# A change to a kernel

A Trainium2 kernel in raw Bass. Each change is traced through the code before it is run; then its result is given, and at the end why.

## The inputs

From the reference program:

~~~python
kernel_name = 'mk_flamingo_gated_d2_seqx_r8_4fc3f5'
~~~

The reference program's inputs, by name, type and shape:

~~~text
x: float32 [16, 128, 128]
ctx_1024: float32 [16, 120, 128]
g_xattn: float32 [2]
g_ffn: float32 [2]
L0_xattn_Wq: float32 [128, 128]
L0_xattn_bq: float32 [128]
L0_xattn_Wk: float32 [128, 128]
L0_xattn_bk: float32 [128]
L0_xattn_Wv: float32 [128, 128]
L0_xattn_bv: float32 [128]
L0_xattn_Wo: float32 [128, 128]
L0_xattn_bo: float32 [128]
L0_ffn_norm_scale: float32 [128]
L0_ffn_wg: float32 [128, 16]
L0_ffn_bg: float32 [16]
L0_ffn_w1: float32 [16, 128, 256]
L0_ffn_b1: float32 [16, 256]
L0_ffn_w2: float32 [16, 128, 128]
L0_ffn_b2: float32 [16, 128]
L1_xattn_Wq: float32 [128, 128]
L1_xattn_bq: float32 [128]
L1_xattn_Wk: float32 [128, 128]
L1_xattn_bk: float32 [128]
L1_xattn_Wv: float32 [128, 128]
L1_xattn_bv: float32 [128]
L1_ffn_W_exp: float32 [128, 512]
L1_ffn_b_exp: float32 [512]
L1_ffn_up_weights: float32 [9, 256, 2, 2]
L1_ffn_up_bias: float32 [512]
L1_ffn_down_weights: float32 [9, 256, 2, 2]
L1_ffn_W_con: float32 [512, 128]
L1_ffn_b_con: float32 [128]
L1_ffn_down_bias: float32 [128]
~~~

## The kernel

This version passes the check below. Parts that the changes do not touch are left out, as marked.

~~~python
from contextlib import ExitStack
import numpy as np
import concourse.bass as bass
from concourse import mybir
F32 = mybir.dt.float32
F32R = mybir.dt.float32r
ALU = mybir.AluOpType
ACT = mybir.ActivationFunctionType
AX = mybir.AxisListType
P = 128
GB = 4
LIMIT = 7.0
ALPHA = 1.702
EPS = 1e-5
GELU_LIMIT = float(LIMIT / (1.0 + np.exp(-ALPHA * LIMIT)))
class Own:
    def __init__(self, eng, sem):
        self.eng, self.sem, self.n, self.base = eng, sem, 0, 0
    def then_wait(self, ins):
        ins.then_inc(self.sem, 1)
        self.n += 1
        self.eng.wait_ge(self.sem, self.base + self.n)
    def mark(self, ins):
        ins.then_inc(self.sem, 1)
        self.n += 1
    def wait(self):
        self.eng.wait_ge(self.sem, self.base + self.n)
def flamingo_layers(nc, a, out):
    NT, NB, D = a["x"].shape
    M = a["ctx_1024"].shape[2]
    E = a["L0_ffn_wg"].shape[1]
    HD = 8
    H = D // HD
    HG = 4
    HR = H // HG
    G = NB // GB
    GT = GB * NT
    HID = a["L1_ffn_W_exp"].shape[1] * P
    HC = HID // P
    BLK = 16
    NBLK = P // BLK
    LOW, HIGH = HC * BLK, HC * NBLK
    NLOW, NHIGH = 4, 3
    assert 2 ** NLOW == BLK and 2 ** NHIGH == NBLK and HC == 4
    MAX_ROW, ZERO_ROW = 3, 7
    LAG, XT_AT, LG_AT, CX_AT, CQ_AT, CS_AT, EXP_AT, CP_AT, CV_AT, GT_AT = 3, 2, 3, 8, 9, 10, 11, 12, 13, 10
    NORM4 = 8
    HALF = NB // 2
    SCALE = HD ** -0.5
    assert NT == P and D == P and H == HG * HR
    with ExitStack() as ctx:
        def sb(name, shape, dt=F32):
            return ctx.enter_context(nc.sbuf_tensor(name, shape, dt))
        def sem(name):
            return ctx.enter_context(nc.semaphore(name))
        x_sb = sb("x_sb", [P, NB, D])
        xr = sb("xr", [P, NB, D])
        v_all = sb("v_all", [M, NB, 2 * D])
        v1_all = v_all[:, :, D:2 * D]
        k1_all = sb("k1_all", [P, NB * M])
        ks = sb("ks", [P, 2, HR, GB * M])
        w1_hi = sb("w1_hi", [P, E, 2, P], F32R)
        w1_lo = sb("w1_lo", [P, E, 2, P], F32R)
        w2_sb = x_sb
        stats = sb("stats", [P, NB, 6])
        mean = sb("mean", [P, NB])
        rr = sb("rr", [P, 2, NB])
        rstd, rms = rr[:, 0, :], rr[:, 1, :]
        warm = sb("warm", [P, 2])
        rings = sb("rings", [P, 7, 2, GT])
        ident = sb("ident", [P, P])
        which = sb("which", [P, 32])
        NG = 4
        gates = sb("gates", [P, NG, GT])
        NW = 7
        wt = sb("wt", [P, NW, P])
        WK0, WV0, WV1, WK1, WQ0, WO0, WQ1 = range(NW)
        rows = sb("rows", [P, 5 * D + 4 + E])
        bcast = rows[:, 0:5 * D].rearrange("p (i d) -> p i d", i=5)
        graw, bg_bc = rows[:, 5 * D:5 * D + 4], rows[:, 5 * D + 4:5 * D + 4 + E]
        BV0, BV1, BO, BC, BD = range(5)
# ... lines 82 to 93 left out
        xn = sb("xn", [P, GB, D])
# ... lines 95 to 118 left out
        gate_rows = nc.dram_tensor("gate_rows", [2, E, GT], F32, kind="Internal").ap()
# ... lines 120 to 125 left out
        xo = wide[:, 1, :].rearrange("p (b d) -> p b d", b=GB)
# ... lines 127 to 142 left out
        UP_L, UP_H, DN_L, DN_H, W_T, HALFWAY, TWO, ONE = range(8)
        def chunk(i, c):
            return mats[:, i, c * P:(c + 1) * P]
# ... lines 146 to 161 left out
        bank = [ctx.enter_context(nc.psum_tensor(f"bank{i}", [P, 512], F32)) for i in range(8)]
        SB, PK, PQ, TP, PO = bank[0:4], bank[4], bank[5], bank[6], bank[7]
        OF = (2, 3, 0, 1)
        def score_bank(b, n):
            return bank[(HG * b + n) % 3]
        def turned_bank(b, gg):
            return bank[3 + (HG * b + gg) % 3]
        names = """ld_x0 ld_x1 ld_x2 ld_x3 ld_wa ld_wb ld_kb ld_small ld_w2 ld_moe ld_exp ld_con ld_fly ctx_ld0 ctx_ld1 ctx_ld2 ctx_ld3 id_rdy consts qs_zero ks_fill
            tanh_rdy xr_rdy xn_rdy xn_turned bvb_rdy bo_mm v1_rdy xnt_rdy
            k0_mm kt_rdy k1_mm k1_rdy v_mm v_rdy q_mm qt_rdy ks_ld0 ks_ld1 qs_ld0 qs_ld1
            s_mm nt_rdy nt_turned mxr_rdy mx_ld0 mx_ld1 bo_rdy st_mm exp_rdy v_st pv_mm ot_rdy ot_turned on_rdy on_turned ont_rdy o_mm x1_rdy
            w1_split b1_rdy
            m_xn m_turned m_xnt m_xh m_xl m_lg_mm m_lgd m_exp m_gf m_g_turned gt_st m_gt m_ha m_hb m_gate0 m_gate1 m_gate2 m_gate3 m_sg m_eb m_eq
            m_ec m_s m_y m_ys m_ys_turned m_x2 c_xn c_turned c_xnt c_q c_qt c_s c_max c_exp c_p_turned c_pt c_pv c_x3
            ln2_var ln2_pow x1_st c_st c_rs x3_st d_rs m_xo m_cmp m_ties d_xn d_bias d_turned d_xnt d_h d_g d_o d_x4 d_out dve_own pool_own bw_ld0 bw_ld1
            sums_rdy up_mats up_mm1 up_ev1 up_mm2 up_ev2 ub_mm1 ub_ev1 ub_mm2 ub_rdy up_crossed up_turned wup_rdy
            dn_crossed dn_mm1 dn_ev1 dn_mm2 wd_rdy upb_rdy""".split()
        s = {n: sem(n) for n in names}
        CH = (SB[1], SB[3], PQ, SB[2], PO)
        def need(eng, name, value):
            if not isinstance(value, int) or value > 0:
                eng.wait_ge(s[name], value)
        def pipelined(eng, body):
            for g in range(G):
                body(g)
        def first(g):
            return isinstance(g, int) and g == 0
        def last(g):
            return isinstance(g, int) and g == G - 1
        def high(g):
            return xhl[:, :, :].rearrange("p s c -> p (s c)")[:, bass.ds((g % 2) * 2 * GT, GT)]
        def low(g):
            return xhl[:, :, :].rearrange("p s c -> p (s c)")[:, bass.ds((g % 2) * 2 * GT + GT, GT)]
        def stack_k(eng, g):
            eng.dma_start(ks[0:P:4, g % 2, :, :], kt_row[:, g, :]).then_inc(s[f"ks_ld{g % 2}"], 16)
        def stack_q(eng, g):
            eng.dma_start(qs[0:P:4, g % 2, :, :], q_rows[g]).then_inc(s[f"qs_ld{g % 2}"], 16)
        block = ctx.enter_context(nc.Block())
        @block.sync
        def _(sp):
            def rows_in(g):
                sp.dma_start(x_sb[:, g * GB:(g + 1) * GB, :],
                             a["x"][:, g * GB:(g + 1) * GB, :]).then_inc(s[f"ld_x{g}"], 16)
# ... lines 205 to 229 left out
            def stack_max(b):
                sp.wait_ge(s["mxr_rdy"], b + 1)
                sp.dma_start(qs[MAX_ROW:P:32, (b // GB) % 2, :, b % GB * P:(b % GB + 1) * P], mxr[:, b % 2, :]
                             ).then_inc(s[f"mx_ld{b % 2}"], 16)
# ... lines 234 to 255 left out
            for g in range(G + 1):
                seqs = slice(g * GB, (g + 1) * GB) if g < G - 1 else slice((g + G - 1) * 2, (g + G) * 2)
                sp.wait_ge(s["d_x4"], g + 1)
                sp.dma_start(out[:, seqs, :], xr[:, seqs, :]).then_inc(s["d_out"], 16)
            sp.wait_ge(s["d_out"], 16 * (G + 1))
        @block.gpsimd
        def _(pool):
# ... lines 263 to 268 left out
            NQ = E // 4
            def fetch(n):
                if n < NQ:
                    src = a["L0_ffn_w1"][:, 4 * n:4 * n + 4, :, :]
                    dst = bw[:, n % 2, :].rearrange("p (e t c) -> p e t c", e=4, t=2)
                    pool.dma_start(dst, src).then_inc(s[f"bw_ld{n % 2}"], 16)
            def fetched(n):
                pool.wait_ge(s[f"bw_ld{n % 2}"], 16 * (n // 2 + 1))
            def inverse_root(k, n, both, at=0):
                pool.wait_ge(s["ln2_var"], k)
                j = 2 if both else 1
                pool.tensor_tensor(cs[:, 1, 0:j, at:at + n], cs[:, 0, 0:j, at:at + n],
                                   minus_half[:, 0:1].unsqueeze(2).to_broadcast([P, j, n]), ALU.pow
                                   ).then_inc(s["ln2_pow"], 1)
            def swapped(t, width, S):
                v = t[:, 0:width]
                return bass.AP(tensor=v.tensor, offset=v.offset + S,
                               ap=[v.ap[0], [2 * S, width // (2 * S)], [-S, 2], [1, S]])
            def paired(t, width, S):
                v = t[:, 0:width]
                return bass.AP(tensor=v.tensor, offset=v.offset,
                               ap=[v.ap[0], [2 * S, width // (2 * S)], [S, 2], [1, S]])
            def straight(dst, w, src):
                own.mark(pool.tensor_tensor(dst, w, src, ALU.mult))
            def crossed(dst, w, src, S, width):
                own.mark(pool.tensor_tensor(paired(dst, width, S), paired(w, width, S), swapped(src, width, S), ALU.mult))
            def summed(dst, a_, b_):
                own.wait()
                own.then_wait(pool.tensor_tensor(dst, a_, b_, ALU.add))
            inverse_root(1, GB, False)
            pool.wait_ge(s["ld_kb"], 16)
            pool.tensor_copy(bvb[:, :], bcol[:, CV0:CV0 + 1].to_broadcast([P, P])).then_inc(s["bvb_rdy"], 1)
            inverse_root(2, NB - GB, False)
            pool.memset(qs[:, 1, :, :], 0.0).then_inc(s["qs_zero"], 1)
# ... lines 303 to 306 left out
            pool.wait_ge(s["consts"], 1)
            pool.tensor_scalar(b1c[:, :], b1_in[:, 1, :], 1.0, None, ALU.add).then_inc(s["b1_rdy"], 1)
            def compact(src, first, stages, width):
                step = 2 * width
                for k, S in enumerate(stages):
                    w = flies[:, first + k * step:first + (k + 1) * step]
                    straight(blocks[:, 2, 0:width], w[:, 0:width], src)
                    crossed(blocks[:, 3, :], w[:, width:step], src, S, width)
                    src = blocks[:, k % 2, 0:width]
                    summed(src, blocks[:, 2, 0:width], blocks[:, 3, 0:width])
                return src
            def spread_low(m, src):
                return pool.tensor_tensor(
                    mats[:, m, :].rearrange("p (c b j) -> p c b j", c=HC, b=NBLK),
                    src.rearrange("p (c j) -> p c j", c=HC).unsqueeze(2).to_broadcast([P, HC, NBLK, BLK]),
                    of_block.unsqueeze(1).unsqueeze(3).to_broadcast([P, HC, NBLK, BLK]), ALU.mult)
            def spread_high(m, src):
                return pool.tensor_tensor(
                    mats[:, m, :].rearrange("p (c b j) -> p c b j", c=HC, b=NBLK),
                    src.rearrange("p (c b) -> p c b", c=HC).unsqueeze(3).to_broadcast([P, HC, NBLK, BLK]),
                    in_block.unsqueeze(1).unsqueeze(1).to_broadcast([P, HC, NBLK, BLK]), ALU.mult)
            def across(x, w, S):
                one, two = mats[:, ONE, :], mats[:, TWO, :]
                own.mark(pool.tensor_tensor(one.rearrange("p (c d) -> p c d", c=HC), x.rearrange("p (c d) -> p c d", c=HC),
                                            w[:, 0, :].unsqueeze(2).to_broadcast([P, HC, P]), ALU.mult))
                other = bass.AP(tensor=x.tensor, offset=x.offset + S * P,
                                ap=[x.ap[0]] + ([[2 * P, 2], [-P, 2], [1, P]] if S == 1 else [[-2 * P, 2], [P, 2], [1, P]]))
                own.then_wait(pool.tensor_tensor(two.rearrange("p (a b d) -> p a b d", a=2, b=2), other,
                                                 w[:, 1, :].rearrange("p (a b) -> p a b", a=2).unsqueeze(3).to_broadcast([P, 2, 2, P]), ALU.mult))
                return pool.tensor_tensor(x, one, two, ALU.add)
# ... lines 337 to 348 left out
            def split(q):
                fetched(q)
                src = bw[:, q % 2, :].rearrange("p (e t c) -> p e t c", e=4, t=2)
                hi, lo = w1_hi[:, 4 * q:4 * q + 4, :, :], w1_lo[:, 4 * q:4 * q + 4, :, :]
                own.then_wait(pool.tensor_copy(hi, src))
                ins = pool.tensor_tensor(lo, src, hi.bitcast(F32), ALU.subtract)
                ins.then_inc(s["w1_split"], 1)
                pool.wait_ge(s["w1_split"], q + 1)
                fetch(q + 2)
# ... lines 358 to 360 left out
            for g in range(G):
                rows_ = slice(g * GB, (g + 1) * GB)
                pool.tensor_tensor(xr[:, rows_, :], x_sb[:, rows_, :],
                                   bcast[:, BO, :].unsqueeze(1).to_broadcast([P, GB, D]), ALU.add).then_inc(s["xr_rdy"], 1)
            own.then_wait(pool.tensor_tensor(bcd[:, :], bcast[:, BC, :], bcast[:, BD, :], ALU.add))
            own.then_wait(pool.tensor_scalar(bcd[:, :], bcd[:, :], tg[:, 3:4], None, ALU.mult))
            own.then_wait(spread_high(DN_H, compact(ones_high[:, :], L2 + H2, (4, 2, 1), HIGH)))
            own.then_wait(spread_low(DN_L, compact(ones_low[:, :], L2 + 2 * H2, (8, 4, 2, 1), LOW)))
# ... lines 369 to 378 left out
            def up_bias_stages():
                pool.wait_ge(s["ub_rdy"], 1)
                for k in range(2):
                    src, w = ubx[:, k, :], ubw2[:, k, :, :]
                    straight(blocks[:, 2, 0:HC], w[:, 0, :], src)
                    crossed(ubx[:, 2, :], w[:, 1, :], src, 2 ** k, HC)
                    summed(ubx[:, (k + 1) % 2, :], blocks[:, 2, 0:HC], ubx[:, 2, :])
                pool.tensor_tensor(upb[:, :], ubx[:, 0, :], up_bias, ALU.add).then_inc(s["upb_rdy"], 1)
            def values1(g):
                seqs = slice(g * GB, (g + 1) * GB)
                pool.wait_ge(s["v_rdy"], 2 * G)
                pool.tensor_tensor(v1_all[:, seqs, :], v1_all[:, seqs, :],
                                   bcast[0:M, BV1, :].unsqueeze(1).to_broadcast([M, GB, D]), ALU.add).then_inc(s["v1_rdy"], 1)
            up_bias_stages()
            for i in range(G):
                values1(i)
            def norm_scales(stat, mean_, scales, n, both=False):
                j = 2 if both else 1
                d, v = pcs[:, 0, 0, 0:n], pcs[:, 1, 0, 0:n]
                var, root, sq = (pcs[:, i, 0:j, 0:n] for i in (2, 3, 4))
                own.mark(pool.tensor_tensor(mean_, stat[:, :, 1], stat[:, :, 4], ALU.add))
                own.mark(pool.tensor_tensor(d, stat[:, :, 1], stat[:, :, 4], ALU.subtract))
                own.then_wait(pool.tensor_tensor(v, stat[:, :, 2], stat[:, :, 5], ALU.add))
                own.mark(pool.tensor_scalar(mean_, mean_, 0.5, None, ALU.mult))
                own.mark(pool.tensor_scalar(d, d, 0.5, None, ALU.mult))
                own.then_wait(pool.tensor_scalar(v, v, 1.0 / D, EPS, ALU.mult, ALU.add))
                own.then_wait(pool.tensor_tensor(d, d, d, ALU.mult))
                own.then_wait(pool.tensor_tensor(var[:, 0, :], d, v, ALU.add))
                if both:
                    own.then_wait(pool.tensor_scalar(var[:, 1, :], var[:, 0, :], 1.0 + EPS, -EPS, ALU.mult, ALU.add))
                own.then_wait(pool.tensor_tensor(root, var, minus_half[:, 0:1].unsqueeze(2).to_broadcast([P, j, n]), ALU.pow))
                own.then_wait(pool.tensor_tensor(sq, root, root, ALU.mult))
                own.then_wait(pool.tensor_tensor(sq, sq, var, ALU.mult))
                own.then_wait(pool.tensor_scalar(sq, sq, -0.5, 1.5, ALU.mult, ALU.add))
                return pool.tensor_tensor(scales, root, sq, ALU.mult)
            def scaled_rows(dst, g, scales):
                rows_ = slice(g * GB, (g + 1) * GB)
                own.then_wait(pool.tensor_tensor(dst, xr[:, rows_, :],
                                                 mean[:, rows_].unsqueeze(2).to_broadcast([P, GB, D]), ALU.subtract))
                return pool.tensor_tensor(dst, dst, scales[:, rows_].unsqueeze(2).to_broadcast([P, GB, D]), ALU.mult)
            def norm2(half):
                b = slice(half * HALF, (half + 1) * HALF)
                pool.wait_ge(s["x1_st"], (half + 1) * HALF)
                own.then_wait(norm_scales(stats[:, b, :], mean[:, b], rr[:, :, b], HALF, True))
            def attn1_scales(g):
                pool.wait_ge(s["c_st"], g + 1)
                norm_scales(cst, cmean[:, :], crstd[:, :].unsqueeze(1), GB).then_inc(s["c_rs"], 1)
            def remainders(g):
                pool.wait_ge(s["m_xh"], g + 1)
                pool.tensor_tensor(low(g), xnt[:, :], high(g).bitcast(F32), ALU.subtract).then_inc(s["m_xl"], 1)
            def norm_rows(g):
                pool.wait_ge(s["x1_rdy"], (g + 1) * GB)
                need(pool, "m_turned", g)
                scaled_rows(xn[:, :, :], g, rms).then_inc(s["m_xn"], 1)
            def rows_again(g):
                need(pool, "c_turned", g)
                scaled_rows(xo, g, rstd).then_inc(s["m_xo"], 1)
            def router_ties(g):
                pool.wait_ge(s["m_cmp"], g)
                src = 3
                for k, step in enumerate((1, 2, 4, 8)):
                    dst = 4 + k % 2
                    own.mark(pool.tensor_copy(gw[:, dst, :, 0:step], gw[:, src, :, 0:step]))
                    ins = pool.tensor_tensor(gw[:, dst, :, step:E], gw[:, src, :, step:E],
                                             gw[:, src, :, 0:E - step], ALU.add)
                    if step < 8:
                        own.then_wait(ins)
                    src = dst
                ins.then_inc(s["m_ties"], 1)
            def with_biases(g):
                pool.wait_ge(s["d_xn"], g + 1)
                rows_ = xr[:, g * GB:(g + 1) * GB, :]
                pool.tensor_tensor(rows_, rows_, bcd[:, :].unsqueeze(1).to_broadcast([P, GB, D]), ALU.add
                                   ).then_inc(s["d_bias"], 1)
            def mixture(g):
                if first(g):
                    router_ties(1)
                    pool.wait_ge(s["m_gf"], 2)
                    remainders(1)
                    norm2(1)
                    norm_rows(2)
                else:
                    rows_again(g - 1)
                    if not last(g):
                        remainders(g + 1)
                    attn1_scales(g - 1)
                    if not last(g):
                        router_ties(g + 1)
                        pool.wait_ge(s["m_gf"], g + 2)
                    if g + 2 < G:
                        norm_rows(g + 2)
                    if last(g):
                        pool.wait_ge(s["x3_st"], G - 2)
                        norm_scales(stats[:, 0:2 * GB, :], mean[:, 0:2 * GB], rr[:, 0:1, 0:2 * GB], 2 * GB
                                    ).then_inc(s["d_rs"], 1)
                        rows_again(g)
                        with_biases(0)
                        with_biases(1)
            norm2(0)
            norm_rows(0)
            remainders(0)
            pool.wait_ge(s["m_gf"], 1)
            norm_rows(1)
            pipelined(pool, mixture)
            inverse_root(3, GB, False, GB)
            inverse_root(4, GB, False)
            with_biases(2)
            inverse_root(5, GB, False)
            with_biases(3)
        @block.scalar
        def _(act):
            def context_in(g):
                act.dma_start(ctx_t[:, g, :].rearrange("p (b m) -> p b m", b=GB),
                              a["ctx_1024"][:, g * GB:(g + 1) * GB, :]).then_inc(s[f"ctx_ld{g}"], 16)
            context_in(0)
# ... lines 494 to 498 left out
            def keys0(g):
                act.wait_ge(s["k0_mm"], g + 1)
                act.activation(kt_row[:, g, :], bank[4][:, 0:GB * M], ACT.Identity,
                               bias=bcol[:, CK0:CK0 + 1]).then_inc(s["kt_rdy"], 1)
            def keys1(g):
                act.wait_ge(s["k1_mm"], g + 1)
                act.activation(k1_all[:, g * GB * M:(g + 1) * GB * M], bank[5][:, 0:GB * M], ACT.Identity,
                               bias=bcol[:, CK1:CK1 + 1]).then_inc(s["k1_rdy"], 1)
            def both_values(g):
                for half in range(2):
                    b = g * GB + 2 * half
                    act.wait_ge(s["v_mm"], 2 * g + half + 1)
                    act.activation(v_all[:, b:b + 2, :], bank[6 + half][0:M, :].rearrange("p (u d) -> p u d", u=2),
                                   ACT.Copy).then_inc(s["v_rdy"], 1)
            def rows_t(g):
                act.wait_ge(s["xn_turned"], g + 1)
                if g >= 1:
                    act.wait_ge(s["q_mm"], g)
                act.activation(xnt[:, :], bank[3][:, :], ACT.Copy).then_inc(s["xnt_rdy"], 1)
            def queries(g):
                act.wait_ge(s["q_mm"], g + 1)
                act.activation(q_rows[g], bank[2][:, :], ACT.Identity,
                               bias=bcol[:, CQ0:CQ0 + 1]).then_inc(s["qt_rdy"], 1)
            act.wait_ge(s["ld_kb"], 16)
            for g in range(2):
# ... lines 524 to 542 left out
            def spread_values(b):
                act.wait_ge(s["v_rdy"], b // 2 + 1)
                if b >= 2:
                    act.wait_ge(s["pv_mm"], b - 1)
                for i in range(2):
                    ins = act.activation(
                        vst[:, b % 2, :, :].rearrange("p (x i) c -> p x i c", i=2)[:, :, i, 16 * i:16 * i + HD],
                        v_all[:, b, 0:D].rearrange("p (x i d) -> p x i d", i=2, d=HD)[:, :, i, :], ACT.Copy)
                ins.then_inc(s["v_st"], 1)
            def exps(b, gg):
                n = b * HG + gg
                act.wait_ge(s["st_mm"], n + 1)
                act.activation(prob[b % 2][:, gg, :], turned_bank(b, gg)[0:M, :], ACT.Exp, scale=SCALE).then_inc(s["exp_rdy"], 1)
            def heads_out(b):
                act.wait_ge(s["pv_mm"], b + 1)
                act.activation(ot[:, :], PO[:, 0:2 * P], ACT.Copy).then_inc(s["ot_rdy"], 1)
            def turned_max(b):
                act.wait_ge(s["nt_turned"], b + 1)
                need(act, f"mx_ld{b % 2}", 16 * (b // 2))
                act.activation(mxr[:, b % 2, :], TP[0:HG * HR, 0:P], ACT.Copy).then_inc(s["mxr_rdy"], 1)
            def attn_t(b):
                act.wait_ge(s["on_turned"], b + 1)
                act.activation(ont[:, :], TP[:, 0:P], ACT.Copy).then_inc(s["ont_rdy"], 1)
            def normed_t(g):
                act.wait_ge(s["m_turned"], g + 1)
                need(act, "m_xl", g)
                act.activation(xnt[:, :], (SB[0] if first(g) else PQ)[:, :], ACT.Copy, scale=bcol[:, CNS:CNS + 1]
                               ).then_inc(s["m_xnt"], 1)
            def high_t(g):
                act.wait_ge(s["m_xnt"], g + 1)
                act.activation(high(g), xnt[:, :], ACT.Copy).then_inc(s["m_xh"], 1)
            def router_exp(g):
                act.wait_ge(s["m_lgd"], g + 1)
                act.activation(gw[:, 1, :, :], gw[:, 0, :, :], ACT.Exp).then_inc(s["m_exp"], 1)
            def gates_t(g):
                act.wait_ge(s["m_g_turned"], g + 1)
                need(act, "gt_st", 16 * (g - 1))
                need(act, "m_y", (g - 2) * E + 1)
                act.activation(gt[:, g % 2, :], (SB[0] if first(g) else PO)[0:E, :], ACT.Copy).then_inc(s["m_gt"], 1)
                act.wait_ge(s["m_gt"], g + 1)
                need(act, "m_eq", (g - 1) * E)
                act.dma_start(gate_rows[g % 2, :, :], gt[:, g % 2, :]).then_inc(s["gt_st"], 16)
            def taken(mm, dst, src, done):
                act.wait_ge(s[mm], 1)
                act.activation(dst, src, ACT.Copy).then_inc(s[done], 1)
            act.wait_ge(s["consts"], 1)
            turned_max(0)
# ... lines 590 to 592 left out
            for b in range(NB + 2):
# ... lines 594 to 605 left out
                if b == NB:
                    gates_t(0)
                    taken("dn_mm2", wdn_flat, SB[1][:, :], "wd_rdy")
                if 0 <= b - 1 < NB:
                    heads_out(b - 1)
                if b == NB - 2:
                    normed_t(0)
                if 0 <= b - 2:
                    attn_t(b - 2)
                if b < NB:
                    exps(b, 2)
                    exps(b, 3)
                if b == NB - 2:
                    high_t(0)
                    taken("dn_mm1", mats[:, HALFWAY, :], SB[1][:, :], "dn_ev1")
                if b + 1 < NB:
                    spread_values(b + 1)
            def attn1_xt(g):
                act.wait_ge(s["c_turned"], g + 1)
                act.activation(xct, TP[:, :], ACT.Copy).then_inc(s["c_xnt"], 1)
            def attn1_qt(g):
                act.wait_ge(s["c_q"], g + 1)
                act.activation(qt, TP[:, :], ACT.Identity, bias=bcol[:, CQ1:CQ1 + 1]).then_inc(s["c_qt"], 1)
            def attn1_exp(g):
                act.wait_ge(s["c_max"], g + 1)
                for u in range(GB):
                    act.activation(p1[:, u, :], TP[:, u * M:(u + 1) * M], ACT.Exp, bias=mx1[:, u:u + 1],
                                   accum_out=sm1[:, u:u + 1]).then_inc(s["c_exp"], 1)
            def attn1_pt(g):
                act.wait_ge(s["c_p_turned"], g + 1)
                act.activation(p1t, TP[0:M, :], ACT.Copy).then_inc(s["c_pt"], 1)
            def mixed(g):
                act.wait_ge(s["m_y"], g * E + E)
                act.activation(ys, SB[0][:, :], ACT.Copy).then_inc(s["m_ys"], 1)
            def mixture(g):
                for e in range(E):
# ... lines 642 to 644 left out
                    act.activation(esg[:, e % 2, :], SB[1 + e % 2][:, :], ACT.Gelu_apprx_sigmoid,
                                   bias=b1_in[:, 0, e:e + 1]).then_inc(s["m_sg"], 1)
                    act.wait_ge(s["m_hb"], n)
                    need(act, "m_ec", n - 2)
                    act.activation(eb[:, e % 2, :], (SB[3], PK)[e % 2][:, :], ACT.Identity,
                                   bias=b1c[:, e:e + 1]).then_inc(s["m_eb"], 1)
                    if e == LAG - 1 and not first(g):
                        mixed(g - 1)
# ... lines 653 to 655 left out
                    if e == CX_AT and not first(g):
                        attn1_xt(g - 1)
                    if e == CQ_AT and not first(g):
                        attn1_qt(g - 1)
                    if e == LG_AT + 2 and not last(g):
                        router_exp(g + 1)
                    if e == EXP_AT and not first(g):
                        attn1_exp(g - 1)
                    if e == CP_AT and not first(g):
                        attn1_pt(g - 1)
                    if e == GT_AT + 1 and not last(g):
                        gates_t(g + 1)
            def hidden_xt(g):
                act.wait_ge(s["d_turned"], g + 1)
                act.activation(xnts[g % 2], (TP if g == 0 else PK)[:, :], ACT.Copy).then_inc(s["d_xnt"], 1)
            def hidden(g, c):
                need(act, "d_o", g - 1)
                act.wait_ge(s["d_h"], g * HC + c + 1)
                act.activation(hid[g % 2][c], CH[(g * HC + c) % 5][:, :], ACT.Gelu, bias=upb[:, c:c + 1]).then_inc(s["d_g"], 1)
            def hidden_half(c, i):
                g, t = G - 1, slice(i * GT // 2, (i + 1) * GT // 2)
                act.wait_ge(s["d_o"], g - 1)
                act.wait_ge(s["d_h"], (g + i) * HC + c + 1)
                act.activation(hid[g % 2][c][:, t], CH[((g + i) * HC + c) % 5][:, t], ACT.Gelu, bias=upb[:, c:c + 1]).then_inc(s["d_g"], 1)
            pipelined(act, mixture)
            hidden_xt(0)
# ... lines 682 to 703 left out
        def _(pe):
            pe.wait_ge(s["id_rdy"], 1)
            def keys0(g):
                pe.wait_ge(s[f"ctx_ld{g}"], 16)
                if g >= 1:
                    pe.wait_ge(s["kt_rdy"], g)
                pe.matmul(bank[4][:, 0:GB * M], wt[:, WK0, :], ctx_t[:, g, :], start=True, stop=True).then_inc(s["k0_mm"], 1)
            def keys1(g):
                if g >= 1:
                    pe.wait_ge(s["k1_rdy"], g)
                pe.matmul(bank[5][:, 0:GB * M], wt[:, WK1, :], ctx_t[:, g, :], start=True, stop=True).then_inc(s["k1_mm"], 1)
            def both_values(g):
                for half in range(2):
                    if g >= 1:
                        pe.wait_ge(s["v_rdy"], 2 * g - 1 + half)
                    for u in (2 * half, 2 * half + 1):
                        mm = pe.matmul(bank[6 + half][0:M, (u % 2) * 2 * D:(u % 2 + 1) * 2 * D],
                                       ctx_t[:, g, u * M:(u + 1) * M],
                                       wt[:, WV0:WV0 + 2, :].rearrange("p i c -> p (i c)"), start=True, stop=True)
                    mm.then_inc(s["v_mm"], 1)
            def turn_rows0(g):
                pe.wait_ge(s["xn_rdy"], g + 1)
                if g >= 1:
                    pe.wait_ge(s["xnt_rdy"], g)
                for u in range(GB):
                    mm = pe.transpose(bank[3][:, u * P:(u + 1) * P], xn_all[:, g * GB + u, :], ident[:, :])
                mm.then_inc(s["xn_turned"], 1)
            def queries(g):
                pe.wait_ge(s["xnt_rdy"], g + 1)
                if g >= 1:
                    pe.wait_ge(s["qt_rdy"], g)
                pe.matmul(bank[2][:, :], wt[:, WQ0, :], xnt[:, :], start=True, stop=True).then_inc(s["q_mm"], 1)
# ... lines 736 to 751 left out
            def rows_of(b):
                return (b // GB) % 2, slice(b % GB * M, (b % GB + 1) * M), slice(b % GB * P, (b % GB + 1) * P)
# ... lines 754 to 780 left out
            def turn_max(b):
                pe.wait_ge(s["nt_rdy"], (b + 1) * HG)
                need(pe, "x1_rdy", b - 3)
                pe.transpose(TP[0:HG * HR, 0:P], nt[:, b % 2, :, :].rearrange("p g c -> p (g c)"), ident[:, :]).then_inc(s["nt_turned"], 1)
# ... lines 785 to 796 left out
            def turn_heads(b):
                pe.wait_ge(s["ot_rdy"], b + 1)
                for half in range(2):
                    mm = pe.transpose(PO[:, half * P:(1 + half) * P], ot[:, half * P:(half + 1) * P], ident[:, :])
                mm.then_inc(s["ot_turned"], 1)
            def turn_attn(b):
                pe.wait_ge(s["on_rdy"], b + 1)
                pe.wait_ge(s["mxr_rdy"], min(b + 4, NB))
                need(pe, "x1_rdy", b)
                pe.transpose(TP[:, 0:P], on[:, :, :].rearrange("p h d -> p (h d)"), ident[:, :]).then_inc(s["on_turned"], 1)
            def project(b):
                pe.wait_ge(s["ont_rdy"], b + 1)
                pe.matmul(TP[:, 0:P], ont[:, :], wt[:, WO0, :], start=True, stop=True).then_inc(s["o_mm"], 1)
            def turn_normed(g):
                pe.wait_ge(s["m_xn"], g + 1)
                need(pe, "m_lgd", g)
                for u in range(GB):
                    mm = pe.transpose((SB[0] if first(g) else PQ)[:, u * P:(u + 1) * P], xn[:, u, :], ident[:, :])
                mm.then_inc(s["m_turned"], 1)
            def logits(g):
                pe.wait_ge(s["m_xnt"], g + 1)
                for u in range(GB):
                    mm = pe.matmul((SB[0] if first(g) else PQ)[:, u * E:(u + 1) * E], xnt[:, u * P:(u + 1) * P], wg_sb[:, :],
                                   start=True, stop=True)
                mm.then_inc(s["m_lg_mm"], 1)
            def turn_gates(g):
                pe.wait_ge(s["m_gf"], g + 1)
                need(pe, "m_gt", g)
                for u in range(GB):
                    mm = pe.transpose((SB[0] if first(g) else PO)[0:E, u * P:(u + 1) * P], gf[:, u, :], ident[:, :])
                mm.then_inc(s["m_g_turned"], 1)
            def keep_busy(bk, n):
                for _ in range(n):
                    pe.matmul(bk[:, 0:2 * P], ident[:, :], wt[:, WK0:WK0 + 2, :].rearrange("p i c -> p (i c)"),
                              start=True, stop=True)
# ... lines 832 to 844 left out
            def products(bk, m, rhs, done):
                for c in range(HC):
                    mm = pe.matmul(bk[:, c * P:(c + 1) * P], chunk(m, c), rhs(c), start=True, stop=True)
                mm.then_inc(s[done], 1)
            def bias_products(rhs, done):
                for c in range(HC):
                    mm = pe.matmul(PO[:, c:c + 1], chunk(UP_L if done == "ub_mm1" else UP_H, c), rhs[:, c:c + 1], start=True, stop=True)
                mm.then_inc(s[done], 1)
            def turn_up():
                pe.wait_ge(s["up_crossed"], 1)
                for c in range(HC):
                    mm = pe.transpose(SB[2][:, c * P:(c + 1) * P], chunk(W_T, c), ident[:, :])
                mm.then_inc(s["up_turned"], 1)
            def down_first():
                pe.wait_ge(s["dn_crossed"], 1)
                products(SB[1], DN_H, lambda c: wdn[:, c, :], "dn_mm1")
            def down_second():
                pe.wait_ge(s["dn_ev1"], 1)
                products(SB[1], DN_L, lambda c: chunk(HALFWAY, c), "dn_mm2")
# ... lines 864 to 915 left out
            HA, HB_, Y = SB[1:3], (SB[3], PK), SB[0]
            pe.wait_ge(s["b1_rdy"], 1)
            def up(g, e):
                n = g * E + e + 1
                for branch, bk, read, done in ((0, HA[e % 2], "m_sg", "m_ha"), (1, HB_[e % 2], "m_eb", "m_hb")):
                    need(pe, read, n - 2)
                    pe.matmul(bk[:, :], w1_hi[:, e, branch, :], low(g), start=True, stop=False)
                    pe.matmul(bk[:, :], w1_lo[:, e, branch, :], high(g), start=False, stop=False)
                    pe.matmul(bk[:, :], w1_hi[:, e, branch, :], high(g), start=False, stop=True).then_inc(s[done], 1)
# ... lines 925 to 933 left out
            def turn_mixed(g):
                pe.wait_ge(s["m_ys"], g + 1)
                if first(g):
                    pe.wait_ge(s["x1_rdy"], NB)
                if last(g):
                    pe.wait_ge(s["d_xnt"], 1)
                for u in range(GB):
                    mm = pe.transpose(TP[:, u * P:(u + 1) * P], ys[:, u * P:(u + 1) * P], ident[:, :])
                mm.then_inc(s["m_ys_turned"], 1)
            def turn_rows(g):
                pe.wait_ge(s["d_xn"], g + 1)
                if g == 0:
                    pe.wait_ge(s["c_x3"], G - 1)
                if g >= 2:
                    pe.wait_ge(s["d_xnt"], g)
                for u in range(GB):
                    mm = pe.transpose((TP if g == 0 else PK)[:, u * P:(u + 1) * P], xns[g % 2][:, u, :], ident[:, :])
                mm.then_inc(s["d_turned"], 1)
            def attn1_turn(g):
                pe.wait_ge(s["c_xn"], g + 1)
                pe.wait_ge(s["m_x2"], g + 1)
                for u in range(GB):
                    mm = pe.transpose(TP[:, u * P:(u + 1) * P], xc[:, u, :], ident[:, :])
                mm.then_inc(s["c_turned"], 1)
            def attn1_q(g):
                pe.wait_ge(s["c_xnt"], g + 1)
                pe.matmul(TP[:, :], wt[:, WQ1, :], xct, start=True, stop=True).then_inc(s["c_q"], 1)
            def attn1_scores(g):
                pe.wait_ge(s["c_qt"], g + 1)
                for u in range(GB):
                    mm = pe.matmul(TP[:, u * M:(u + 1) * M], qt[:, u * P:(u + 1) * P],
                                   k1_all[:, bass.ds((g * GB + u) * M, M)], start=True, stop=True)
                mm.then_inc(s["c_s"], 1)
            def attn1_p(g):
                pe.wait_ge(s["c_exp"], (g + 1) * GB)
                for u in range(GB):
                    mm = pe.transpose(TP[0:M, u * P:(u + 1) * P], p1[:, u, :], ident[:, :])
                mm.then_inc(s["c_p_turned"], 1)
            def attn1_values(g):
                pe.wait_ge(s["c_pt"], g + 1)
                pe.wait_ge(s["v1_rdy"], g + 1)
                for u in range(GB):
                    mm = pe.matmul(TP[:, u * P:(u + 1) * P], p1t[:, u * P:(u + 1) * P],
                                   v1_all[:, bass.ds(g * GB + u, 1), :], start=True, stop=True)
                mm.then_inc(s["c_pv"], 1)
# ... lines 979 to 1013 left out
            def hidden_in(g, c):
                pe.wait_ge(s["d_xnt"], g + 1)
                need(pe, "d_g", g * HC + c - 4)
                pe.matmul(CH[(g * HC + c) % 5][:, :], wup[:, c * P:(c + 1) * P], xnts[g % 2], start=True,
                          stop=True).then_inc(s["d_h"], 1)
            def hidden_half(c, i):
                g, t = G - 1, slice(i * GT // 2, (i + 1) * GT // 2)
                pe.wait_ge(s["d_xnt"], g + 1)
                need(pe, "d_g", (g + i) * HC + c - 4)
                pe.matmul(CH[((g + i) * HC + c) % 5][:, t], wup[:, c * P:(c + 1) * P], xnts[g % 2][:, t], start=True,
                          stop=True).then_inc(s["d_h"], 1)
            def hidden_out(g, us):
                pe.wait_ge(s["d_g"], (g + 1) * HC + (HC if g == G - 1 and 3 in us else 0))
                need(pe, "d_x4", g)
                for u in us:
# ... lines 1029 to 1031 left out
                if 3 in us or g == G - 1:
                    mm.then_inc(s["d_o"], 1)
            every = range(GB)
            pe.wait_ge(s["wup_rdy"], 1)
# ... lines 1036 to 1073 left out
        def _(dve):
# ... lines 1075 to 1079 left out
            def variances(n, stat, mean_, both=False, at=0):
# ... lines 1081 to 1091 left out
                if both:
                    own.then_wait(ins)
                    ins = dve.tensor_scalar(cs[:, 0, 1, c], cs[:, 0, 0, c], 1.0 + EPS, -EPS, ALU.mult, ALU.add)
                ins.then_inc(s["ln2_var"], 1)
            def refined(k, n, rstd_, j=1, at=0):
                dve.wait_ge(s["ln2_pow"], k)
                root, sq, v = (cs[:, i, 0:j, at:at + n] for i in (1, 4, 0))
                own.then_wait(dve.tensor_tensor(sq, root, root, ALU.mult))
                own.then_wait(dve.tensor_tensor(sq, sq, v, ALU.mult))
                own.then_wait(dve.tensor_scalar(sq, sq, -0.5, 1.5, ALU.mult, ALU.add))
                own.then_wait(dve.tensor_tensor(rstd_, root, sq, ALU.mult))
            def normed_rows(g):
                for u in range(GB):
                    b = g * GB + u
                    ins = dve.tensor_scalar(xn_all[:, b, :], x_sb[:, b, :], mean[:, b:b + 1], rstd[:, b:b + 1],
                                            ALU.subtract, ALU.mult)
                ins.then_inc(s["xn_rdy"], 1)
            def row_stats0(g):
                dve.wait_ge(s[f"ld_x{g}"], 16)
                for b in range(g * GB, (g + 1) * GB):
                    own.mark(dve.bn_stats(stats[:, b, :], x_sb[:, b, :]))
# ... lines 1113 to 1127 left out
            def row_bias():
                dve.wait_ge(s["ld_small"], 16)
                dve.wait_ge(s["tanh_rdy"], 1)
                own.then_wait(dve.tensor_scalar(bcast[:, BO, :], bcast[:, BO, :], tg[:, 0:1], None, ALU.mult))
                dve.wait_ge(s["bo_mm"], 1)
                dve.scalar_tensor_tensor(bcast[:, BO, :], bank[5][:, 0:P], tg[:, 0:1], bcast[:, BO, :],
                                         ALU.mult, ALU.add).then_inc(s["bo_rdy"], 1)
            def maxima(b, n):
                dve.wait_ge(s["s_mm"], b * HG + n + 1)
                dve.tensor_reduce(nt[:, b % 2, OF[n], :], score_bank(b, n)[:, 0:HR * M].rearrange("p (r m) -> p r m", r=HR),
                                  AX.X, ALU.max, negate=True).then_inc(s["nt_rdy"], 1)
            def weighted(b):
                dve.wait_ge(s["ot_turned"], b + 1)
                pv = PO[:, 0:2 * P].rearrange("p (h c) -> p h c", h=H)
                own.then_wait(dve.reciprocal(rden[:, :], pv[:, :, HD]))
                dve.tensor_tensor(on[:, :, :], pv[:, :, 0:HD], rden[:, :].unsqueeze(2).to_broadcast([P, H, HD]),
                                  ALU.mult).then_inc(s["on_rdy"], 1)
            def residual(b):
                dve.wait_ge(s["o_mm"], b + 1)
                dve.wait_ge(s["xr_rdy"], b // GB + 1)
                dve.scalar_tensor_tensor(xr[:, b, :], TP[:, 0:P], tg[:, 0:1], xr[:, b, :],
                                         ALU.mult, ALU.add).then_inc(s["x1_rdy"], 1)
                dve.wait_ge(s["x1_rdy"], b + 1)
                dve.bn_stats(stats[:, b, :], xr[:, b, :]).then_inc(s["x1_st"], 1)
            def router_top(g):
                dve.wait_ge(s["m_lg_mm"], g + 1)
# ... lines 1154 to 1159 left out
                best = top[:, :, 0:1].to_broadcast([P, GB, E])
                dve.tensor_tensor(gw[:, 0, :, :], lg[:, :, :], best, ALU.subtract).then_inc(s["m_lgd"], 1)
            def router_ties(g):
                fourth = top[:, :, 3:4].to_broadcast([P, GB, E])
                own.mark(dve.tensor_tensor(gw[:, 2, :, :], lg[:, :, :], fourth, ALU.is_gt))
                own.mark(dve.tensor_tensor(gw[:, 3, :, :], lg[:, :, :], fourth, ALU.is_equal))
                own.wait()
                own.mark(dve.tensor_reduce(gs[:, 0, :], gw[:, 2, :, :], AX.X, ALU.add))
                src = 3
                for k, step in enumerate((1, 2, 4, 8)):
                    dst = 4 + k % 2
                    own.mark(dve.tensor_copy(gw[:, dst, :, 0:step], gw[:, src, :, 0:step]))
                    own.mark(dve.tensor_tensor(gw[:, dst, :, step:E], gw[:, src, :, step:E],
                                               gw[:, src, :, 0:E - step], ALU.add))
                    own.wait()
                    src = dst
            def router_above(g):
                fourth = top[:, :, 3:4].to_broadcast([P, GB, E])
                own.mark(dve.tensor_tensor(gw[:, 2, :, :], lg[:, :, :], fourth, ALU.is_gt))
                dve.tensor_tensor(gw[:, 3, :, :], lg[:, :, :], fourth, ALU.is_equal).then_inc(s["m_cmp"], 1)
            def router_chosen(g):
                if not first(g):
# ... lines 1182 to 1190 left out
            def router_gates(g):
                own.then_wait(dve.tensor_reduce(gs[:, 1, :], gw[:, 2, :, :], AX.X, ALU.add))
                own.then_wait(dve.reciprocal(gs[:, 2, :], gs[:, 1, :]))
                need(dve, "m_g_turned", g)
                dve.tensor_tensor(gf[:, :, :], gw[:, 2, :, :], gs[:, 2, :].unsqueeze(2).to_broadcast([P, GB, E]),
                                  ALU.mult).then_inc(s["m_gf"], 1)
# ... lines 1197 to 1228 left out
            def row_stats(g):
                dve.wait_ge(s["m_x2"], g + 1)
                for u in range(GB):
                    b = bass.ds(g * GB + u, 1)
                    own.mark(dve.bn_stats(stats[:, b, :].rearrange("p o s -> p (o s)"),
                                          xr[:, b, :].rearrange("p o d -> p (o d)")))
# ... lines 1235 to 1243 left out
            def attn1_norm(g):
                for u in range(GB):
                    b = g * GB + u
                    ins = dve.tensor_scalar(xc[:, u, :], xr[:, b, :],
                                            cmean[:, u:u + 1], crstd[:, u:u + 1], ALU.subtract, ALU.mult)
                ins.then_inc(s["c_xn"], 1)
            def attn1_maxima(g):
                dve.wait_ge(s["c_s"], g + 1)
                dve.tensor_reduce(mx1[:, :], TP[:, 0:GB * M].rearrange("p (b m) -> p b m", b=GB),
                                  AX.X, ALU.max, negate=True).then_inc(s["c_max"], 1)
            def attn1_sums(g):
                dve.wait_ge(s["c_exp"], (g + 1) * GB)
                own.then_wait(dve.reciprocal(rs1[:, 0, :], sm1[:, :]))
                own.mark(dve.tensor_scalar(rs1[:, 1, :], rs1[:, 0, :], tg[:, 1:2], None, ALU.mult))
            def attn1_residual(g):
                own.wait()
                dve.wait_ge(s["c_pv"], g + 1)
                for u in range(GB):
                    row = xr[:, bass.ds(g * GB + u, 1), :].rearrange("p o d -> p (o d)")
                    ins = dve.scalar_tensor_tensor(row, TP[:, u * P:(u + 1) * P], rs1[:, 1, u:u + 1], row,
                                                   ALU.mult, ALU.add)
                ins.then_inc(s["c_x3"], 1)
# ... lines 1266 to 1275 left out
            def normed(g):
                own.wait()
                need(dve, "d_turned", g - 1)
                for u in range(GB):
                    b = g * GB + u
                    ins = dve.tensor_scalar(xns[g % 2][:, u, :], xr[:, b, :], mean[:, b:b + 1], rstd[:, b:b + 1],
                                            ALU.subtract, ALU.mult)
                ins.then_inc(s["d_xn"], 1)
            def residual4(g, us):
                rows = xr[:, g * GB + us[0]:g * GB + us[-1] + 1, :]
                dve.wait_ge(s["d_bias"], g + 1)
                dve.wait_ge(s["d_o"], g + 1 + (1 if g == G - 1 and 3 in us else 0))
                dve.scalar_tensor_tensor(rows, (TP if g == G - 1 and 3 in us else SB[0])[:, us[0] * P:(us[-1] + 1) * P].rearrange("p (b d) -> p b d", b=len(us)),
                                         tg[:, 3:4], rows, ALU.mult, ALU.add).then_inc(s["d_x4"], 1)
# ... lines 1290 to 1363 left out
def by_row_groups(v):
    return v.reshape((4, 4, 8) + v.shape[1:]).swapaxes(0, 1).swapaxes(1, 2).reshape(v.shape)
def coefficients(w, transposed):
    n = w.shape[1] * 2
    rows = []
    for k, m in enumerate(w):
        v = m.reshape(n // (2 << k), 1 << k, 2, 2)
        one, two = (v[..., 1, 0], v[..., 0, 1]) if transposed else (v[..., 0, 1], v[..., 1, 0])
        rows.append([np.stack([v[..., 0, 0], v[..., 1, 1]], axis=1).reshape(n),
                     np.stack([one, two], axis=1).reshape(n)])
    return np.array(rows)
def compacted(co, high):
    k, n = co.shape[0], co.shape[2]
    v = co.reshape(k, 2, n // P, 8, 16)
    if high:
        return np.tile(v.transpose(4, 0, 1, 2, 3), (8, 1, 1, 1, 1)).reshape(P, -1)
    return np.repeat(v.transpose(3, 0, 1, 2, 4), 16, axis=0).reshape(P, -1)
# ... lines 1381 to 1409 left out
def kernel(**inputs):
# ... lines 1411 to 1414 left out
    for name, v in laid_out({k: np.asarray(v) for k, v in inputs.items()}).items():
        v = np.ascontiguousarray(v)
        arrays[f"in_{name}"] = v
        aps[name] = nc.dram_tensor(f"in_{name}", v.shape, mybir.dt.from_np(v.dtype), kind="ExternalInput").ap()
    shape = arrays["in_x"].shape
    out = nc.dram_tensor("out", shape, F32, kind="ExternalOutput").ap()
# ... lines 1421 to 1424 left out
~~~

## The check

Each version is built for the chip and then run in the instruction-level simulator with its race detector on. The run must end, and the outputs must be finite and agree with the reference within bounds. A version can fail by a data race, a semaphore race, a deadlock, NaN or inf, wrong values, a read of memory that it has not written, or a refusal by the build. The simulator fills memory that was never written with NaN and refuses most reads of bytes that still belong to an earlier tile.

## Change 1, to the kernel above

~~~diff
--- before.py
+++ after.py
@@ -66,6 +66,7 @@
         mean = sb("mean", [P, NB])
         rr = sb("rr", [P, 2, NB])
         rstd, rms = rr[:, 0, :], rr[:, 1, :]
+        shift = sb("shift", [P, 2, NB])
         warm = sb("warm", [P, 2])
         rings = sb("rings", [P, 7, 2, GT])
         ident = sb("ident", [P, P])
@@ -173,7 +174,7 @@
             w1_split b1_rdy
             m_xn m_turned m_xnt m_xh m_xl m_lg_mm m_lgd m_exp m_gf m_g_turned gt_st m_gt m_ha m_hb m_gate0 m_gate1 m_gate2 m_gate3 m_sg m_eb m_eq
             m_ec m_s m_y m_ys m_ys_turned m_x2 c_xn c_turned c_xnt c_q c_qt c_s c_max c_exp c_p_turned c_pt c_pv c_x3
-            ln2_var ln2_pow x1_st c_st c_rs x3_st d_rs m_xo m_cmp m_ties d_xn d_bias d_turned d_xnt d_h d_g d_o d_x4 d_out dve_own pool_own bw_ld0 bw_ld1
+            ln2_var ln2_pow x1_st x1_sc c_st c_rs x3_st d_rs m_xo m_cmp m_ties d_xn d_bias d_turned d_xnt d_h d_g d_o d_x4 d_out dve_own pool_own bw_ld0 bw_ld1
             sums_rdy up_mats up_mm1 up_ev1 up_mm2 up_ev2 ub_mm1 ub_ev1 ub_mm2 ub_rdy up_crossed up_turned wup_rdy
             dn_crossed dn_mm1 dn_ev1 dn_mm2 wd_rdy upb_rdy""".split()
         s = {n: sem(n) for n in names}
@@ -411,28 +412,19 @@
                 own.then_wait(pool.tensor_tensor(sq, sq, var, ALU.mult))
                 own.then_wait(pool.tensor_scalar(sq, sq, -0.5, 1.5, ALU.mult, ALU.add))
                 return pool.tensor_tensor(scales, root, sq, ALU.mult)
-            def scaled_rows(dst, g, scales):
-                rows_ = slice(g * GB, (g + 1) * GB)
-                own.then_wait(pool.tensor_tensor(dst, xr[:, rows_, :],
-                                                 mean[:, rows_].unsqueeze(2).to_broadcast([P, GB, D]), ALU.subtract))
-                return pool.tensor_tensor(dst, dst, scales[:, rows_].unsqueeze(2).to_broadcast([P, GB, D]), ALU.mult)
             def norm2(half):
                 b = slice(half * HALF, (half + 1) * HALF)
                 pool.wait_ge(s["x1_st"], (half + 1) * HALF)
                 own.then_wait(norm_scales(stats[:, b, :], mean[:, b], rr[:, :, b], HALF, True))
+                own.then_wait(pool.tensor_tensor(shift[:, :, b], rr[:, :, b],
+                                                 mean[:, b].unsqueeze(1).to_broadcast([P, 2, HALF]), ALU.mult))
+                pool.tensor_scalar(shift[:, :, b], shift[:, :, b], -1.0, None, ALU.mult).then_inc(s["x1_sc"], 1)
             def attn1_scales(g):
                 pool.wait_ge(s["c_st"], g + 1)
                 norm_scales(cst, cmean[:, :], crstd[:, :].unsqueeze(1), GB).then_inc(s["c_rs"], 1)
             def remainders(g):
                 pool.wait_ge(s["m_xh"], g + 1)
                 pool.tensor_tensor(low(g), xnt[:, :], high(g).bitcast(F32), ALU.subtract).then_inc(s["m_xl"], 1)
-            def norm_rows(g):
-                pool.wait_ge(s["x1_rdy"], (g + 1) * GB)
-                need(pool, "m_turned", g)
-                scaled_rows(xn[:, :, :], g, rms).then_inc(s["m_xn"], 1)
-            def rows_again(g):
-                need(pool, "c_turned", g)
-                scaled_rows(xo, g, rstd).then_inc(s["m_xo"], 1)
             def router_ties(g):
                 pool.wait_ge(s["m_cmp"], g)
                 src = 3
@@ -456,29 +448,22 @@
                     pool.wait_ge(s["m_gf"], 2)
                     remainders(1)
                     norm2(1)
-                    norm_rows(2)
                 else:
-                    rows_again(g - 1)
                     if not last(g):
                         remainders(g + 1)
                     attn1_scales(g - 1)
                     if not last(g):
                         router_ties(g + 1)
                         pool.wait_ge(s["m_gf"], g + 2)
-                    if g + 2 < G:
-                        norm_rows(g + 2)
                     if last(g):
                         pool.wait_ge(s["x3_st"], G - 2)
                         norm_scales(stats[:, 0:2 * GB, :], mean[:, 0:2 * GB], rr[:, 0:1, 0:2 * GB], 2 * GB
                                     ).then_inc(s["d_rs"], 1)
-                        rows_again(g)
                         with_biases(0)
                         with_biases(1)
             norm2(0)
-            norm_rows(0)
             remainders(0)
             pool.wait_ge(s["m_gf"], 1)
-            norm_rows(1)
             pipelined(pool, mixture)
             inverse_root(3, GB, False, GB)
             inverse_root(4, GB, False)
@@ -571,6 +556,20 @@
             def high_t(g):
                 act.wait_ge(s["m_xnt"], g + 1)
                 act.activation(high(g), xnt[:, :], ACT.Copy).then_inc(s["m_xh"], 1)
+            def scaled(dst, g, j):
+                act.wait_ge(s["x1_sc"], g // 2 + 1)
+                for u in range(GB):
+                    b = g * GB + u
+                    ins = act.activation(dst[:, u, :], xr[:, b, :], ACT.Identity,
+                                         scale=rr[:, j, b:b + 1], bias=shift[:, j, b:b + 1])
+                return ins
+            def norm_rows(g):
+                act.wait_ge(s["x1_rdy"], (g + 1) * GB)
+                need(act, "m_turned", g)
+                scaled(xn, g, 1).then_inc(s["m_xn"], 1)
+            def rows_again(g):
+                need(act, "c_turned", g)
+                scaled(xo, g, 0).then_inc(s["m_xo"], 1)
             def router_exp(g):
                 act.wait_ge(s["m_lgd"], g + 1)
                 act.activation(gw[:, 1, :, :], gw[:, 0, :, :], ACT.Exp).then_inc(s["m_exp"], 1)
@@ -665,6 +664,10 @@
                         attn1_pt(g - 1)
                     if e == GT_AT + 1 and not last(g):
                         gates_t(g + 1)
+                    if e == E - 3:
+                        rows_again(g)
+                    if e == E - 2 and g + 2 < G:
+                        norm_rows(g + 2)
             def hidden_xt(g):
                 act.wait_ge(s["d_turned"], g + 1)
                 act.activation(xnts[g % 2], (TP if g == 0 else PK)[:, :], ACT.Copy).then_inc(s["d_xnt"], 1)
~~~

### Trace

1. The diff, hunk by hunk.
 - Hunk 1 allocates `shift` [P, 2, NB] in SBUF, fp32.
 - Hunk 2 adds the semaphore name `x1_sc`.
 - Hunk 3 (pool) deletes `scaled_rows`, `norm_rows` and `rows_again`. It extends `norm2` with two instructions on `shift`, the second incrementing `x1_sc`.
 - Hunk 4 (pool) deletes the calls `norm_rows(2)`, `rows_again(g - 1)`, `norm_rows(g + 2)` and `rows_again(g)` in `mixture`. It also deletes `norm_rows(0)` and `norm_rows(1)` around `remainders(0)`.
 - Hunk 5 (scalar) defines `scaled`, `norm_rows` and `rows_again`. They touch `xr`, `rr`, `shift`, `xn`, `xo`, `m_xn` and `m_xo`.
 - Hunk 6 (scalar `mixture`) adds `rows_again(g)` at `e == E - 3` and `norm_rows(g + 2)` at `e == E - 2` when `g + 2 < G`.

2. Sizes. The names `ld_x0` to `ld_x3` and `ctx_ld0` to `ctx_ld3` are indexed by g, so G = 4, NB = 16 and HALF = 8. The ties loop uses steps 1, 2, 4, 8 with slices `step:E`, consistent with E = 16, so E - 3 = 13 and E - 2 = 14. `shift` takes 2 * 16 * 4 = 128 bytes a partition, which is small growth.

3. Who writes `shift` before its first read? In `norm2(0)`, pool writes `shift[:, :, 0:8]` from `rr[:, :, b]` and `mean[:, b]`. `rr` is closed by `own.then_wait(norm_scales(...))`. `mean` was last written inside `norm_scales`, before several `then_wait` calls, each of which waits for every earlier mark. The product is itself under `then_wait`, and the multiply by -1.0 increments `x1_sc`. On the other side `scaled` waits `x1_sc >= g // 2 + 1`: 1 for groups 0 and 1, 2 for groups 2 and 3. The halves are rows 0:8 and 8:16, so the count matches the rows read. This place holds.

4. Operand legality. `act.activation(dst[:, u, :], xr[:, b, :], ACT.Identity, scale=rr[:, j, b:b + 1], bias=shift[:, j, b:b + 1])` uses two [P, 1] fp32 pointer operands, and all data lies in SBUF. The Trainium skill's page on ScalarE gives out = func(scale * in + bias) with scale and bias as immediates or per-partition pointers, so the form is legal. The algebra is rr * x - rr * mean, equal to (x - mean) * rr. j = 1 selects `rms` and j = 0 selects `rstd`, as the removed `scaled_rows` calls did.

5. Which increments of `m_xn` remain? Previously pool called `norm_rows(0)` before `remainders(0)`, `norm_rows(1)` after the first `m_gf` wait, `norm_rows(2)` in `mixture(0)` and `norm_rows(3)` in `mixture(1)`: four increments. Afterwards the only definition stands in the scalar block, and its only printed call is `if e == E - 2 and g + 2 < G: norm_rows(g + 2)`. That gives g = 0 for group 2 and g = 1 for group 3: two increments. No added line calls it for groups 0 and 1.

6. Could an unprinted scalar line, such as 590 to 605, call `norm_rows(0)`? Lines left out are outside the diff, so they are the same in both versions. In the old version `norm_rows` was a local of the pool function and no such name is printed in the scalar block. The diff itself adds the scalar definition. An old scalar call would thus have had no function to reach. The hunk offsets also agree: hunk 5 maps 571 to 556 and adds 14 lines, and hunk 6 maps 665 to 664, so no hunk hides between them. Groups 0 and 1 have no producer.

7. Who waits on the missing increments? PE runs `turn_normed(0)`, whose first line is `pe.wait_ge(s["m_xn"], g + 1)`, that is 1. Its last transpose is the printed increment of `m_turned`. Scalar, in its loop `for b in range(NB + 2)`, runs `if b == NB - 2: normed_t(0)`, at b = 14, and `normed_t` begins with `act.wait_ge(s["m_turned"], g + 1)`, that is 1.

8. Can scalar get past that to reach the first new `norm_rows`? The new calls sit in scalar `mixture`, entered by `pipelined(act, mixture)` after the whole b loop. Scalar stands at b = 14 until `m_turned` reaches 1. `m_turned` needs PE past `m_xn >= 1`. `m_xn` first rises in scalar `mixture(0)` at e = 14. The cycle is scalar on PE, PE on scalar, with no other printed incrementer of either semaphore. Even if `mixture` were reached, `norm_rows(2)` would wait `m_turned >= 2`, through `need(act, "m_turned", g)`.

9. The trips before the halt. Scalar at b = 0 to 13 does attention work, which the diff leaves alone. Pool reaches `norm2(0)` once `x1_st >= 8`, supplied by DVE's `residual` for rows 0 to 7, then sits in `remainders(0)` at `m_xh >= 1`. `m_xh` comes from `high_t(0)` at b = 14, after `normed_t(0)`, so pool halts as well. DVE would later halt at `router_top(0)` on `m_lg_mm >= 1`. Every compute engine ends on a wait that depends on `m_xn`.

10. Does a race come before the halt? The only new accesses that execute are pool's two writes to `shift`, the second instruction's read of `shift`, and reads of `rr` and `mean` for rows 0:8, ordered as in step 3. `x1_sc` has one incrementing engine, pool, and no reader gets that far. Nothing printed overlaps `shift`.

11. Remaining places, briefly. In the last trip pool's `norm_scales(... rr[:, 0:1, 0:2 * GB] ...)` rewrites `rstd` for rows 0:8, while scalar's `rows_again(0)` and `rows_again(1)` read it. Those reads increment `m_xo` in `mixture(0)` and `mixture(1)`, and `x3_st` for the same groups comes after attention 1. The consumer of `m_xo` lies in partly left out lines, so this is not followed further; the code is not reached.

12. Forecast. The fault met first is the absent producer for groups 0 and 1: `m_xn` stays at 0, `turn_normed(0)` never starts, and scalar stops at b = 14 before the code that could raise it. It holds on every schedule, since it is a matter of counts rather than timing. The run should end in a deadlock.

Verdict before the run: it deadlocks (chance of passing: 3 in 100).

### Result

The version deadlocked.

~~~text
DeadlockException: Deadlock detected!
simulate(): machine quiescent with 37 timeline(s) still parked — deadlock:
  core 0 I-1053: parked on SemWait { wait: SyncWait { sync_type: semaphore, id: 151, ant_name: Some("pv_mm"), wait_mode: sem_ge_imm, wait_value: Some(14), wait_reg: None }, receive_overhead_ns: 8 }
  core 0 I-125: parked on SemWait { wait: SyncWait { sync_type: semaphore, id: 171, ant_name: Some("gt_st"), wait_mode: sem_ge_imm, wait_value: Some(16), wait_reg: None }, receive_overhead_ns: 0 }
  core 0 I-2765: parked on SemWait { wait: SyncWait { sync_type: semaphore, id: 161, ant_name: Some("m_xn"), wait_mode: sem_ge_imm, wait_value: Some(1), wait_reg: None }, receive_overhead_ns: 29 }
[cut]
~~~

## Trying a fix

Step 5 found it: scalar has no `norm_rows` call for groups 0 and 1, hence `m_xn` parked at 1. Step 7's halt is placed slightly late: `pv_mm` at 14 fits `heads_out(13)`, before `normed_t(0)`. Group 0 must therefore be produced before that wait. The message is cut.

~~~diff
--- before.py
+++ after.py
@@ -606,4 +606,6 @@
                     gates_t(0)
                     taken("dn_mm2", wdn_flat, SB[1][:, :], "wd_rdy")
+                if b == NB - 2:
+                    norm_rows(0)
                 if 0 <= b - 1 < NB:
                     heads_out(b - 1)
@@ -617,4 +619,5 @@
                 if b == NB - 2:
                     high_t(0)
+                    norm_rows(1)
                     taken("dn_mm1", mats[:, HALFWAY, :], SB[1][:, :], "dn_ev1")
                 if b + 1 < NB:
~~~

`m_xn` now gets four increments in group order. Scalar evidently reaches `heads_out(13)`, so `norm_rows(0)` directly before it can release PE. `norm_rows(1)` follows `normed_t(0)`, which already waited for `m_turned` at 1, so `xn` is free and `x1_sc` is 1. The remaining risks are waits in left-out lines around the new `rows_again` calls, a hidden alias of `xo`, and rounding that shifts a router choice. Chance of passing: 77 in 100.

The patched version passed the check.

The pass confirms that calls for groups 0 and 1, placed ahead of the waits they feed, cure the deadlock; the patched version was not run on a chip. No run tested either hunk alone. The change is kept whole. The patch adds no wait line, but each added call brings the waits that `norm_rows` and `scaled` already hold into scalar's attention loop. Scalar now does the group 0 and 1 rows between its attention steps, so `heads_out(13)` comes after `norm_rows(0)`. The waits around `rows_again` and any alias of `xo` stand partly in left-out lines, so they cannot be traced here; the simulator reported no fault there.

## Why change 1 failed

The rule comes from the code: a semaphore wait needs an increment that can be reached before it. Before the change Pool called `norm_rows(0)` ahead of `remainders(0)` and `norm_rows(1)` ahead of its `mixture`, so neither depended on scalar leaving its attention loop.

A chip would hang too: the Trainium skill's debugging page lists an unsatisfiable set of semaphore waits as a cause of hangs (not run).

The trace in hindsight. The forecast was right. Step 5 decided it by counting the remaining increments, and step 7 named the PE wait that they leave unmet. One detail of steps 7 and 8 is likely false: they park scalar in `normed_t(0)`, while the message fits `heads_out(13)`, one call earlier in the same trip. With that value of `pv_mm` not reached, step 9's halt of DVE at `router_top(0)` is false as well, since `weighted(13)`, which comes before it, could not pass.

Step 6 excluded a hidden scalar call by argument over left-out lines, and the result shows that no such call was reached before the halt. Step 2 inferred E = 16 from the ties loop. The `m_xo` and `rstd` ordering in step 11 rested on partly left-out lines, and the deadlock left it open. The patched version keeps that access order as far as printed, and it passed the simulator, which settles nothing about the chip.

To carry over. When a producer moves to another engine, list its calls for every group index, the first ones outside the loop included, and check that each stands before that engine's own wait on what the product feeds, and before any wait there for an increment that another engine makes only after its own wait for the product.
